# A change to a kernel

A Trainium2 kernel in raw Bass. Each change is traced through the code before it is run; then its result is given, and at the end why.

## The inputs

From the reference program:

~~~python
kernel_name = 'mk_flamingo_gated_d1_seqx_r4_4389c5'
~~~

The reference program's inputs, by name, type and shape:

~~~text
x: float32 [8, 256, 256]
ctx_1024: float32 [8, 256, 256]
mask_BxS2_bf1: bool [8, 256]
mask_BxSxS2_bf1: bool [8, 256, 256]
g_xattn: float32 [1]
g_ffn: float32 [1]
L0_xattn_Wq: float32 [256, 256]
L0_xattn_Wk: float32 [256, 256]
L0_xattn_Wv: float32 [256, 256]
L0_xattn_Wo: float32 [256, 256]
L0_xattn_bo: float32 [256]
L0_ffn_clip_x: float32 [1]
L0_ffn_clip_down: float32 [1]
L0_ffn_w_gate: float32 [704, 256]
L0_ffn_w_up: float32 [704, 256]
L0_ffn_w_down: float32 [256, 704]
~~~

## The kernel

This version passes the check below. Parts that the changes do not touch are left out, as marked.

~~~python
from contextlib import ExitStack
import concourse.bass as bass
from concourse import mybir
P = 128
ALU = mybir.AluOpType
ACT = mybir.ActivationFunctionType
AX = mybir.AxisListType
F32 = mybir.dt.float32
BF16 = mybir.dt.bfloat16
U8 = mybir.dt.uint8
MAGIC = 12582912.0
QMAX = 127.0
MASKED = 1e30
EPS = 1e-5
class Chain:
    def __init__(self, engine, sem):
        self.engine, self.sem, self.base, self.n = engine, sem, 0, 0
    def then(self, instruction):
        instruction.then_inc(self.sem, 1)
        self.n += 1
        return self.base + self.n
    def wait(self):
        self.engine.wait_ge(self.sem, self.base + self.n)
    def step(self, instruction):
        self.then(instruction)
        self.wait()
    def loop(self, i, per_iteration):
        self.before = self.base + self.n
# ... lines 29 to 33 left out
def flamingo_block(nc, x, ctx_in, mask_rows, mask_full, g_xattn, g_ffn, Wq, Wk, Wv, Wo, bo,
                   clip_x, clip_down, w_gate, w_up, w_down, out):
    B, S, E = x.shape
    I = w_gate.shape[0]
    H = 16
    D = E // H
    EC = E // P
    QC = S // P
    NT = B * QC
    T = B * S
    IC = -(-I // P)
    ILAST = I - (IC - 1) * P
    GROUPS = H // 4
    TERM_GROUPS = ((0, 3, 0), (3, 2, 1), (5, 1, 2))
    HI, MID, LO = (0, 2), (1, 1), (2, 0)
# ... lines 49 to 63 stand in the diff
    scratch = nc.dram_tensor("qk_parts", (B, 2, 3, E, S), BF16).ap()
    x_dram = x.rearrange("b (c p) e -> p (b c) e", p=P)
    ctx_dram = ctx_in.rearrange("b (c p) e -> p (b c) e", p=P)
    out_dram = out.rearrange("b (c p) e -> p (b c) e", p=P)
    with ExitStack() as stack:
        def sb(name, shape, dt=F32):
            return stack.enter_context(nc.sbuf_tensor(name, shape, dt))
        def pb(name, shape, dt=F32):
            return stack.enter_context(nc.psum_tensor(name, shape, dt))
        def sem(name):
            return stack.enter_context(nc.semaphore(name))
        x_rows = sb("x_rows", [P, NT, E])
        w_t = sb("w_t", [P, 4, EC, E])
        v_all = sb("v_all", [P, NT, E])
        v_cur = sb("v_cur", [P, 2, QC, H, 2 * D])
        mask_u8 = sb("mask_u8", [P, NT, S], U8)
        mask_bias = sb("mask_bias", [P, NT, S], BF16)
        wgu_rows = sb("wgu_rows", [P, 2, IC, E])
        wd_rows = sb("wd_rows", [P, EC, I])
        wgu_b = sb("wgu_b", [P, 2, IC, E], BF16)
        wd_b = sb("wd_b", [P, EC, I], BF16)
        wgu_t = sb("wgu_t", [P, 2, EC, IC * P], BF16)
        wd_t = sb("wd_t", [P, IC, E], BF16)
        ident_f = sb("ident_f", [P, P])
        ident_b = sb("ident_b", [P, P], BF16)
        ones_f = sb("ones_f", [P, P])
        tg_bo = sb("tg_bo", [P, E])
        wd_scale = sb("wd_scale", [P, E])
        wd_diag = sb("wd_diag", [P, EC, P])
# ... lines 93 to 99 stand in the diff
        newton = sb("newton", [P, 3, QC])
        minus_half = sb("minus_half", [P, QC])
        stats2 = sb("stats2", [P, QC, 6])
# ... lines 103 to 121 left out
        words = 2 * H * S // 2
        q_st = big[:, 0:words].bitcast(BF16).rearrange("p (a h s) -> p a h s", a=2, h=H)
        k_st = big[:, words:2 * words].bitcast(BF16).rearrange("p (a h s) -> p a h s", a=2, h=H)
        ctx_rows = big[:, 2 * words:2 * words + 2 * QC * E].rearrange("p (a c e) -> p a c e", a=2, c=QC)
        p_buf = big[:, 2 * words:2 * words + HH * QC * S].rearrange("p (h c s) -> p h c s", h=HH, c=QC)
        h_all = big[:, :].rearrange("p (c t) -> p c t", c=IC)
        arena = sb("arena", [P, 8192])
        used = [0]
        def part(size, first=False):
            used[0] = size if first else used[0] + size
            assert used[0] <= 8192
            return arena[:, used[0] - size:used[0]]
        w_rows = part(4 * EC * E, True).rearrange("p (w c e) -> p w c e", w=4, c=EC)
        xn = part(2 * QC * E).rearrange("p (a c e) -> p a c e", a=2, c=QC)
        xn_t = part(2 * EC * S).rearrange("p (a n) -> p a n", a=2)
# ... lines 137 to 144 stand in the diff
        xq_t = part(EC * T // 2).bitcast(BF16).rearrange("p (c t) -> p c t", c=EC)
        silu = part(3 * CW).rearrange("p (a t) -> p a t", a=3)
        up_scaled = part(CW)
        h_round = wgu_rows[:].rearrange("p g c e -> p (g c e)").rearrange(
            "p (a c t) -> p a c t", a=CT, c=IC)
        hq = part(IC * T // 2, True).bitcast(BF16).rearrange("p (c t) -> p c t", c=IC)
        bank_a = pb("bank_a", [P, 2, 512])
        bank_b = pb("bank_b", [P, 4, 512])
        bank_o = pb("bank_o", [P, 512])
        bank_m = pb("bank_m", [P, 512])
        spare = (bank_o, bank_m)
        x_in = [sem(f"x_in{p}") for p in range(2)]
        c_in = [sem(f"c_in{p}") for p in range(2)]
        w_in = [sem(f"w_in{w}") for w in range(4)]
        ffn_w_in, mask_in, pad_in, small_in = sem("ffn_w_in"), sem("mask_in"), sem("pad_in"), sem("small_in")
        parts_out = [sem(f"parts_out{p}") for p in range(2)]
        stack_in = [[sem(f"stack_in{p}{h}") for h in range(2)] for p in range(2)]
# ... lines 162 to 168 stand in the diff
        all_ready, full_counted, full_ready = sem("all_ready"), sem("full_counted"), sem("full_ready")
        stats_done, rstd_done, xn_ready = sem("stats_done"), sem("rstd_done"), sem("xn_ready")
        xt_done, ct_done = sem("xt_done"), sem("ct_done")
# ... lines 172 to 177 left out
        wq_tr, wq_ready = sem("wq_tr"), sem("wq_ready")
        diag_ready, diag_done, wd_scale_ready = sem("diag_ready"), sem("diag_done"), sem("wd_scale_ready")
        a_done, max_done = sem("a_done"), sem("max_done")
# ... lines 181 to 189 stand in the diff
        rs2_ready, amax_part, amax_spread, scale_ready = (
            sem("rs2_ready"), sem("amax_part"), sem("amax_spread"), sem("scale_ready"))
        poison_sum, x_over_scale, last_hat = sem("poison_sum"), sem("x_over_scale"), sem("last_hat")
# ... lines 193 to 203 left out
        def tiles(b):
            return slice(QC * b, QC * b + QC) if isinstance(b, int) else bass.ds(b * QC, QC)
        def tile(t):
            return slice(t, t + 1) if isinstance(t, int) else bass.ds(t, 1)
# ... lines 208 to 215 stand in the diff
            if b >= 2:
                queue.wait_ge(ct_done, b - 1)
            queue.dma_start(ctx_rows[:, b % 2], ctx_dram[:, tiles(b)]).then_inc(c_in[b % 2], 16)
# ... lines 219 to 226 left out
        def pairs(engine, first, last, step):
            with engine.Fori(0, (last - first + 1) // 2) as i:
                step(i * 2 + first, first % 2, i)
                step(i * 2 + (first + 1), 1 - first % 2, i)
        @block.sync
        def _(sp):
# ... lines 233 to 259 left out
            def stack_load(b, p, half):
# ... lines 261 to 263 left out
                for at, n, k in TERM_GROUPS:
                    sp.dma_start(q_st[at * D:(at + n) * D, p, h], parts_of[0][0:n * D, h]).then_inc(done, 16)
# ... lines 266 to 272 left out
            for b in range(B):
# ... lines 274 to 282 left out
                if 2 <= b <= 5:
                    first, half = divmod(b - 2, 2)
                    sp.wait_ge(parts_out[first], 32)
# ... lines 286 to 288 left out
            def step(b, p, i=None, ahead=True, after=True):
                max_rows(b, p, 1)
                if after:
                    sp.wait_ge(s_done, H * b + HH)
# ... lines 293 to 295 left out
                if after:
                    sp.wait_ge(s_done, H * b + H)
# ... lines 298 to 312 left out
        def _(pool):
            chain = Chain(pool, pool_chain)
            pool.memset(ident_f[:], 0.0).then_inc(idents, 1)
            pool.memset(ident_b[:], 0.0).then_inc(idents, 1)
            pool.wait_ge(idents, 2)
            for m in (ident_f, ident_b):
# ... lines 319 to 324 left out
            def rstd(y, var, v, t, out):
# ... lines 326 to 328 left out
                chain.step(pool.tensor_tensor(t, v, y, ALU.mult))
                chain.step(pool.tensor_tensor(v, t, y, ALU.mult))
                alone(pool)
                chain.step(pool.tensor_scalar(t, v, -0.5, 1.5, ALU.mult, ALU.add))
                alone(pool)
                return pool.tensor_tensor(out, y, t, ALU.mult)
# ... lines 335 to 351 left out
            with pool.Fori(0, 2) as i:
                chain.loop(i, 10)
# ... lines 354 to 359 stand in the diff
                                 v_all[:, tiles(b)].rearrange("p c (h d) -> p c h d", h=H)).then_inc(v_ready, 1)
            def max_split(b, half):
                pool.wait_ge(mf_done, 2 * b + half + 1)
# ... lines 363 to 370 left out
            def hat(b):
                pool.wait_ge(v_ready, b + 1)
                pool.wait_ge(rs2_ready, b + 2)
                for c in range(QC):
                    t = tile(b * QC + c)
                    done = pool.tensor_scalar(v_all[:, t].squeeze(1), x_rows[:, t].squeeze(1), mv2_now[:, c, 0:1],
                                              rs2[:, t], ALU.subtract, ALU.mult)
                done.then_inc(hat_done, 1)
            def step(b, p, i=None, first=False, early=False, ahead=True):
                if not first:
                    pool.wait_ge(max_in[1], 32 * b)
                max_split(b, 1)
                pool.tensor_tensor(x_rows[:, tiles(b)], x_rows[:, tiles(b)],
                                   tg_bo[:].unsqueeze(1).to_broadcast([P, QC, E]), ALU.add
                                   ).then_inc(x_res_ready, 1)
                if ahead:
                    if not first:
                        pool.wait_ge(pv_done, GROUPS * b)
# ... lines 389 to 391 left out
                if ahead:
                    pool.wait_ge(max_in[0], 32 * (b + 1))
                    max_split(b + 1, 0)
                if not first:
# ... lines 396 to 414 left out
            pool.wait_ge(pv_done, GROUPS * B)
# ... lines 416 to 438 left out
        def _(act):
# ... lines 440 to 444 left out
            def weight_copy(n):
                act.wait_ge(w_tr, n + 1)
                src = spare[n % 2][:].rearrange("p (c f) -> p c f", c=EC)
                if n < 2:
                    for c in range(EC):
                        done = act.activation(w_t[:, n, c].rearrange("p (d h) -> p d h", d=D),
                                              src[:, c].rearrange("p (h d) -> p d h", d=D), ACT.Copy)
                else:
                    done = act.activation(w_t[:, n], src, ACT.Copy)
                done.then_inc(w_ready, 1)
            def xt_copy(b, p):
                act.wait_ge(xt_done, b + 1)
                act.activation(xn_t[:, p], bank_b[:, p], ACT.Copy).then_inc(xn_t_ready, 1)
            def project(b, p, j, ahead=True, pieces=(0, 0, 0), middle=None):
                for w, done in enumerate((q_done, k_done)):
# ... lines 460 to 462 left out
                    act.activation(parts[:, p, w, HI[w]], bank_a[:, w], ACT.Copy).then_inc(hi_done, 1)
# ... lines 464 to 467 left out
                for w in range(2):
                    act.wait_ge(res_done, 2 * b + w + 3)
                    act.activation(parts[:, p, w, MID[w]], resid[:, p, w], ACT.Copy).then_inc(mid_done, 1)
                    if w == 0:
                        act.wait_ge(v_done, b + 1)
                        act.activation(v_all[:, tiles(b)], bank_o[:].rearrange("p (c e) -> p c e", c=QC), ACT.Copy
                                       ).then_inc(v_stored, 1)
                if ahead:
                    xt_copy(b + 2, p)
                round_weights(pieces[1], pieces[2])
            for n in range(2):
                weight_copy(n)
            xt_copy(0, 0)
            weight_copy(2)
            xt_copy(1, 1)
            act.wait_ge(consts, 3)
            def max_copy(b, half, start=False):
                act.wait_ge(mt_done, 2 * b + half + 1)
                if not start:
                    act.wait_ge(mp_done, 2 * b + half - 1)
                act.activation(max_f[:, half], bank_m[0:HH, 0:S], ACT.Copy).then_inc(mf_done, 1)
# ... lines 489 to 491 left out
            def round_weights(first, last):
                if last > first:
                    act.wait_ge(w_scaled, 1)
                for rows, n, r in weight_pieces[first:last]:
                    act.activation(rows, rows, ACT.Identity, scale=w_inv[0:r, n:n + 1], bias=magic[0:r]
                                   ).then_inc(w_rounded, 1)
            def mask_biases(b):
                act.wait_ge(mask_in, 16)
                t = bass.ds(b * (2 * QC), 2 * QC)
                act.activation(mask_bias[:, t], mask_u8[:, t], ACT.Identity, scale=MASKED, bias=minus_masked[:]
# ... lines 502 to 504 left out
                mask_biases(b)
            pairs(act, 0, 3, project_and_mask)
# ... lines 507 to 516 stand in the diff
                act.wait_ge(s_done, H * b + h + 1)
                if not (start and h < HH):
# ... lines 519 to 533 stand in the diff
                if n < 6:
                    g, c = n // 3, 2 * (n % 3)
                    w = min(2 * P, I - c * P)
                    act.activation(wgu_t[:, g, :, c * P:c * P + w],
                                   bank[:, 0:2 * EC * P].rearrange("p (k f) -> p k f", k=EC)[:, :, 0:w],
                                   ACT.Copy).then_inc(wq_ready, 1)
                elif n < 9:
                    c = 2 * (n - 6)
                    w = 2 if n < 8 else 1
                    act.activation(wd_t[:, c:c + w], bank[:, 0:w * E].rearrange("p (c e) -> p c e", c=w),
# ... lines 544 to 563 stand in the diff
                        ffn_weights(h - HH)
            step(0, 0, first=True)
# ... lines 566 to 576 stand in the diff
            for c in range(QC):
                t = (B - 1) * QC + c
                done = act.activation(v_all[:, t], v_all[:, t], ACT.Copy, scale=rs2[:, t:t + 1])
            done.then_inc(last_hat, 1)
            act.wait_ge(scale_ready, 1)
            def xq_copy(n):
                act.wait_ge(xq_tr, n + 1)
                act.activation(xq_t[:, :, bass.ds(n * CW, CW)],
                               bank_m[:].bitcast(BF16).rearrange("p (k t) -> p k t", k=EC), ACT.Copy
                               ).then_inc(xq_t_ready, 1)
            def silus(n, copy=True):
                for c in range(IC):
# ... lines 589 to 592 left out
                    act.activation(silu[0:r, c % 3], bank_b[0:r, c % 3], ACT.Silu,
                                   scale=w_scale_x[0:r, c:c + 1]).then_inc(silu_done, 1)
                    if c in POOL_CHUNKS:
                        act.wait_ge(up_done, u + 1)
                        act.activation(up_scaled[:], bank_a[:, 0], ACT.Copy, scale=w_scale_x[:, IC + c:IC + c + 1]
# ... lines 598 to 600 left out
            act.activation(xq[:, 1].rearrange("p t e -> p (t e)"), hats(1), ACT.Identity, scale=INV_X, bias=magic[:]
# ... lines 602 to 607 left out
            with act.Fori(0, NCH) as n:
                for q in range(CT):
                    t = n * CT + q
                    act.wait_ge(y_free, t + 1)
                    act.activation(h_round[:, q], h_all[:, :, bass.ds(t * P, P)], ACT.Identity,
                                   scale=INV_H, bias=magic[:]).then_inc(y_rounded, 1)
        @block.vector
        def _(dve):
            chain = Chain(dve, dve_chain)
            dve.memset(v_cur[:, :, :, :, D:2 * D], 1.0).then_inc(consts, 1)
# ... lines 618 to 622 left out
            def stats(b, p, j):
# ... lines 624 to 627 left out
                chain.wait()
# ... lines 629 to 641 left out
            def maxima(b, p, h, bank):
                dve.wait_ge(a_done, H * b + h + 1)
# ... lines 644 to 674 left out
            stats(2, 0, 1)
# ... lines 676 to 686 left out
            chain.wait()
# ... lines 688 to 690 left out
            chain.step(dve.tensor_tensor(poison[:], mask_sum[:], bank_m[:, 0:NT], ALU.min))
            dve.tensor_copy(full_rows[:], bank_m[:, NT:NT + 1]).then_inc(full_ready, 1)
            dve.wait_ge(tanhs, 2)
            dve.tensor_scalar(tg_bo[:], tg_bo[:], TG[:, 0:1], None, ALU.mult).then_inc(tg_ready, 1)
            chain.step(dve.tensor_scalar(EXPC, EXPC, 1.0, None, ALU.add))
            chain.then(dve.reciprocal(SIG, EXPC))
            chain.step(dve.reciprocal(poison[:], poison[:]))
            chain.step(dve.tensor_scalar(poison[:], poison[:], 0.0, None, ALU.mult))
# ... lines 699 to 701 left out
            chain.step(dve.tensor_scalar(w_scale[:], w_amax[:], 1.0 / QMAX, None, ALU.mult))
            dve.reciprocal(w_inv[:], w_scale[:]).then_inc(w_scaled, 1)
            project(5, 1, 2, st=False)
            def project_and_maxima(b, p, first):
                for w in range(2):
                    maxima(0, 0, first + 2 * w, bank_b[:, 2 * w])
                    maxima(0, 0, first + 2 * w + 1, bank_b[:, 2 * w + 1])
                    dve.wait_ge(hi_done, 2 * b + w + 1)
                    dve.tensor_tensor(resid[:, p, w], bank_a[:, w], parts[:, p, w, HI[w]], ALU.subtract
                                      ).then_inc(res_done, 1)
                for h in range(first + 4, first + HH):
# ... lines 713 to 728 stand in the diff
                for c in range(QC):
                    t = tile(b * QC + c)
                    done = dve.scalar_tensor_tensor(x_rows[:, t].squeeze(1), bank_m[:, c * E:(c + 1) * E],
                                                    gate_x[:, t], x_rows[:, t].squeeze(1), ALU.mult, ALU.add)
                done.then_inc(x2_done, 1)
            def row_stats(b, c):
                dve.wait_ge(x2_done, b + 1)
                alone(dve)
                chain.then(dve.bn_stats(stats2[:, c], x_rows[:, tile(b * QC + c)]))
            def row_means(b):
                chain.wait()
                if isinstance(b, int):
                    dve.wait_ge(rs2_ready, b + 1)
                    if b:
                        dve.wait_ge(hat_done, b)
                else:
                    dve.wait_ge(hat_done, b)
                alone(dve)
                for c in range(QC):
                    done = dve.bn_aggr(mv2_now[:, c], stats2[:, c])
                done.then_inc(means_done, 1)
            def row_maxima(b):
                dve.wait_ge(hat_done, b + 1)
                dve.tensor_reduce(row_max[:, tiles(b)], v_all[:, tiles(b)], axis=AX.X, op=ALU.max,
                                  apply_absolute_value=True).then_inc(row_done, 1)
            def last_row_maxima():
                dve.wait_ge(means_done, B)
                dve.wait_ge(v_ready, B)
                for c in range(QC):
                    chain.then(dve.tensor_scalar(v_all[:, (B - 1) * QC + c], x_rows[:, (B - 1) * QC + c], mv2_now[:, c, 0:1], None,
                                                 ALU.subtract))
                chain.wait()
                dve.tensor_reduce(row_max[:, tiles(B - 1)], v_all[:, tiles(B - 1)], axis=AX.X, op=ALU.max, apply_absolute_value=True
                                  ).then_inc(row_done, 1)
            def whole_weights(u):
                ranges = ((wgu_b[:, :, 0:IC - 1], wgu_rows[:, :, 0:IC - 1]),
                          (wgu_b[0:ILAST, :, IC - 1], wgu_rows[0:ILAST, :, IC - 1]), (wd_b[:], wd_rows[:]))
                if u == 0:
                    dve.wait_ge(w_rounded, 2 * IC + EC)
                    for whole, rounded in ranges:
                        chain.then(dve.tensor_scalar(whole, rounded, -MAGIC, None, ALU.add))
                if u == 2:
                    chain.wait()
                    for whole, _ in ranges:
                        done = dve.tensor_scalar(whole, whole, QMAX, -QMAX - 1, ALU.min, ALU.max)
                    done.then_inc(w_whole, 1)
                if u == 3:
                    for c in range(EC):
                        done = dve.tensor_scalar(wd_diag[:, c], ident_f[:], w_scale[:, 2 * IC + c:2 * IC + c + 1],
                                                 None, ALU.mult)
                    done.then_inc(diag_ready, 1)
            def other(what, b, p):
                if what == "residual":
                    residual(b)
                elif what == "means":
# ... lines 784 to 793 stand in the diff
                        other(what, of, q)
                    if h == H - 2 and not early:
                        row_maxima(b - 2)
                    if ahead:
# ... lines 798 to 803 stand in the diff
                chain.loop(i, 12)
                step(i * 2 + 2, 0)
                step(i * 2 + 3, 1)
# ... lines 807 to 816 stand in the diff
            chain.then(dve.tensor_tensor(SIG[:, 0:1], SIG[:, 0:1], PALL, ALU.add))
            dve.tensor_copy(wd_scale[:], bank_o[:, 0:E]).then_inc(wd_scale_ready, 1)
            dve.wait_ge(rs2_ready, B + 1)
            dve.wait_ge(row_done, B)
            last = slice((B - 1) * QC, B * QC)
            chain.step(dve.tensor_tensor(row_max[:, last], row_max[:, last], rs2[:, last], ALU.mult))
            dve.tensor_reduce(TMP, row_max[:], axis=AX.X, op=ALU.max).then_inc(amax_part, 1)
            dve.wait_ge(amax_spread, 1)
            chain.step(dve.tensor_reduce(AMAX, bank_m[:, 0:P], axis=AX.X, op=ALU.max))
            chain.step(dve.tensor_scalar(S_X, AMAX, SIG[:, 0:1], 1.0 / QMAX, ALU.mult, ALU.mult))
            dve.reciprocal(INV_X, S_X).then_inc(scale_ready, 1)
            dve.wait_ge(scale_ready, 1)
            def quantise(n, a):
                dve.wait_ge(xq_tr, n)
                if isinstance(n, int):
# ... lines 832 to 834 left out
                chain.then(dve.tensor_scalar(xq_b[:], xq[:, tile(a)].squeeze(1), -MAGIC, QMAX, ALU.add, ALU.min))
            def clip():
                chain.wait()
                dve.tensor_scalar(xq_b[:], xq_b[:], -QMAX - 1, None, ALU.max).then_inc(xq_ready, 1)
            chain.step(dve.tensor_scalar(xq[:, 0].rearrange("p t e -> p (t e)"), hats(0), INV_X, MAGIC, ALU.mult, ALU.add))
            chain.then(dve.tensor_scalar(xq_b[:], xq[:, 0], -MAGIC, QMAX, ALU.add, ALU.min))
            chain.then(dve.tensor_scalar(w_scale_x[:], w_scale[:, 0:2 * IC], S_X, None, ALU.mult))
# ... lines 842 to 846 left out
            def h_maximum(n, c):
# ... lines 848 to 852 left out
                chain.then(dve.tensor_reduce(h_max[0:r, tile(u)], h_all[0:r, c, bass.ds(n * CW, CW)], axis=AX.X, op=ALU.max,
                                             apply_absolute_value=True))
            def products(n, ahead=False):
                for c, maxima_of in zip(DVE_CHUNKS, ((), (0,), (2, 1), (3,))):
# ... lines 857 to 859 left out
                    dve.scalar_tensor_tensor(h_all[0:r, c, bass.ds(n * CW, CW)], up_banks[c % 3][0:r],
                                             w_scale_x[0:r, IC + c:IC + c + 1], silu[0:r, c % 3],
                                             ALU.mult, ALU.mult).then_inc(h_done, 1)
# ... lines 863 to 876 left out
            chain.wait()
# ... lines 878 to 880 left out
            chain.step(dve.tensor_scalar(S_H, HMAX, SIG[:, 1:2], 1.0 / QMAX, ALU.mult, ALU.mult))
            dve.reciprocal(INV_H, S_H).then_inc(h_scale_ready, 1)
            chain.step(dve.tensor_scalar(OUT_S, S_H, TG[:, 1:2], None, ALU.mult))
            chain.then(dve.tensor_scalar(wd_scale[:], wd_scale[:], OUT_S, None, ALU.mult))
            def whole(b):
# ... lines 886 to 889 left out
                def clip_tile(i):
                    t = slice(i * P, (i + 1) * P)
# ... lines 892 to 902 left out
            def scale_down(b):
                if b == 0:
                    chain.wait()
                dve.wait_ge(down_done, b + 1)
                dve.tensor_tensor(v_all[:, tiles(b)], bank_b[:, b % 4].rearrange("p (c e) -> p c e", c=QC),
                                  wd_scale[:].unsqueeze(1).to_broadcast([P, QC, E]), ALU.mult
# ... lines 909 to 918 left out
        @block.tensor
        def _(pe):
# ... lines 921 to 931 stand in the diff
                for k in range(EC):
                    for c in range(QC):
                        done = tr(bank_b[:, p, k * S + c * P:k * S + (c + 1) * P],
                                  xn[:, p, c, k * P:(k + 1) * P], ident_f[:])
                done.then_inc(xt_done, 1)
                pe.wait_ge(c_in[p], 16 * j + 16)
                for k in range(EC):
                    for c in range(QC):
                        done = tr(bank_b[:, 2 + p, k * S + c * P:k * S + (c + 1) * P],
                                  ctx_rows[:, p, c, k * P:(k + 1) * P], ident_f[:])
                done.then_inc(ct_done, 1)
            def max_tr(b, p, half, used):
                pe.wait_ge(*used)
                pe.wait_ge(max_done, H * b + HH * (half + 1))
                for c in range(QC):
                    done = tr(bank_m[0:HH, c * P:(c + 1) * P], neg_max[:, p, c, HH * half:HH * (half + 1)],
                              ident_f[:])
                done.then_inc(mt_done, 1)
                return mf_done, 2 * b + half + 1
            def early_scores(h, masked):
                if h % HH == 0:
                    pe.wait_ge(stack_in[0][h // HH], 96)
# ... lines 954 to 960 left out
                for c in range(QC):
                    to = bank_b[:, h % 4, c * S:(c + 1) * S]
                    done = mm(to, q_st[0:KR, 0, h, c * P:(c + 1) * P], k_st[0:KR, 0, h], start=True, stop=not masked)
                    if masked:
                        done = mm(to, ident_b[:], mask_bias[:, c], start=False, stop=True)
                done.then_inc(a_done, 1)
            def project(b, p, j, ahead=True, between=None):
                for w, (src, ready, done) in enumerate(((xn_t, xn_t_ready, q_done), (ctx_t, ctx_t_ready, k_done))):
                    pe.wait_ge(ready, b + 1)
                    pe.wait_ge(res_done, 2 * b + w + 1)
                    for f in range(EC):
                        for k in range(EC):
                            last = mm(bank_a[:, w, f * S:(f + 1) * S], w_t[:, w, k, f * P:(f + 1) * P],
                                      src[:, p, k * S:(k + 1) * S], start=(k == 0), stop=(k == EC - 1))
# ... lines 975 to 979 left out
                for c in range(QC):
                    for k in range(EC):
                        last = mm(bank_o[:, c * E:(c + 1) * E], ctx_t[:, p, k * S + c * P:k * S + (c + 1) * P],
# ... lines 983 to 987 left out
                if ahead:
                    x_tr(b + 2, p, j + 1)
            weight_tr(0)
            weight_tr(1)
            x_tr(0, 0, 0)
            pe.wait_ge(w_ready, 1)
            weight_tr(2)
            x_tr(1, 1, 0)
            pe.wait_ge(w_ready, 3)
# ... lines 997 to 1007 stand in the diff
            def project_and_scores(b, p, j, first, masked):
# ... lines 1009 to 1015 stand in the diff
            def ffn_weights(n):
                if n == 0:
                    pe.wait_ge(w_whole, 1)
                    pe.wait_ge(max_done, B * H)
                bank = bank_b[:, n % 2].bitcast(BF16)
                if n >= 2:
                    pe.wait_ge(wq_ready, n - 1)
                if n < 6:
                    g = n // 3
                    for k in range(EC):
                        for a in range(2):
                            c = 2 * (n % 3) + a
                            r = P if c < IC - 1 else ILAST
                            done = tr(bank[:, (2 * k + a) * P:(2 * k + a) * P + r],
                                      wgu_b[0:r, g, c, k * P:(k + 1) * P], ident_b[0:r, 0:r])
                else:
                    cs = ((0, 1), (2, 3), (4,), (5,))[n - 6]
                    for a, c in enumerate(cs):
                        r = P if c < IC - 1 else ILAST
                        for f in range(EC):
                            done = tr(bank[0:r, a * E + f * P:a * E + (f + 1) * P],
                                      wd_b[:, f, c * P:c * P + r], ident_b[:])
                done.then_inc(wq_tr, 1)
            def attend(masked):
                def scores_for_max(b, p, j, h):
                    if h % HH == 0:
                        pe.wait_ge(stack_in[p][h // HH], 96 * j + 96)
                    pe.wait_ge(max_done, H * b + h - 3)
                    for c in range(QC):
                        to = bank_b[:, h % 4, c * S:(c + 1) * S]
                        done = mm(to, q_st[0:KR, p, h, c * P:(c + 1) * P], k_st[0:KR, p, h], start=True,
                                  stop=not masked)
                        if masked:
                            done = mm(to, ident_b[:], mask_bias[:, tile(b * QC + c)].squeeze(1), start=False, stop=True)
                    done.then_inc(a_done, 1)
                def scores_for_exp(b, p, h, start=False):
                    if h % HH == 0:
                        pe.wait_ge(max_in[h // HH], 32 * b + 32)
                    if not (start and h < 2):
                        pe.wait_ge(exp_done, H * b + h - 1)
                    for k in range(QC):
                        to = bank_a[:, h % 2, k * S:(k + 1) * S]
                        done = mm(to, k_st[0:KM, p, h, k * P:(k + 1) * P], q_st[0:KM, p, h], start=True,
                                  stop=not masked)
                        for c in range(QC if masked else 0):
                            done = mm(to[:, c * P:(c + 1) * P],
                                      mask_bias[:, tile(b * QC + c), k * P:(k + 1) * P].squeeze(1), ident_b[:],
                                      start=False, stop=(c == QC - 1))
                    done.then_inc(s_done, 1)
                def product_with_v(b, p, g, start=False):
# ... lines 1066 to 1097 stand in the diff
                                      start=(f == 0), stop=(f == EC - 1))
                    done.then_inc(wo_done, 1)
                    return x2_done, b + 1
                def other(what, b, p, used, start=False):
                    if what == "max_tr":
# ... lines 1103 to 1115 stand in the diff
                        scores_for_exp(b, p, h, first)
                        if ahead:
                            scores_for_max(b + 1, 1 - p, j + p, h)
                        for what, of, q in at_head(PE_AT, h, b, p, first, ahead):
# ... lines 1120 to 1129 stand in the diff
                pe.wait_ge(res_done, 2 * B + 2)
                pe.wait_ge(v_stored, B + 1)
                used = step(0, 0, 0, (mf_done, 1), first=True)
                with pe.Fori(0, 3) as i:
                    b = i * 2 + 1
# ... lines 1135 to 1147 stand in the diff
            with pe.Else():
                attend(True)
            pe.wait_ge(*used)
            def spread(to, column):
                return tr(to, column.to_broadcast([P, P]), ident_f[:])
            pe.wait_ge(diag_ready, 1)
            pe.wait_ge(poison_sum, 1)
            mm(bank_o[:, 0:E], ones_f[:], wd_diag[:].rearrange("p c e -> p (c e)"), start=True, stop=True)
            spread(bank_o[:, E:E + P], PSUM_).then_inc(diag_done, 1)
            pe.wait_ge(wq_ready, 10)
            pe.wait_ge(amax_part, 1)
            spread(bank_m[:, 0:P], TMP).then_inc(amax_spread, 1)
            pe.wait_ge(wd_scale_ready, 1)
            def xq_transpose(n):
                pe.wait_ge(xq_ready, n + 1)
                bank = bank_m[:].bitcast(BF16)
                for k in range(EC):
                    for t in range(CT):
                        done = tr(bank[:, k * CW + t * P:k * CW + (t + 1) * P], xq_b[:, t, k * P:(k + 1) * P],
# ... lines 1167 to 1170 left out
            def gate_up(n, ahead=True):
                pe.wait_ge(xq_t_ready, n + 1)
                for c in range(IC):
                    r, u = (P if c < IC - 1 else ILAST), n * IC + c
                    for g, (to, free, done) in enumerate((
# ... lines 1176 to 1179 left out
                        for k in range(EC):
                            last = mm(to, wgu_t[:, g, k, c * P:c * P + r], xq_t[:, k, bass.ds(n * CW, CW)],
                                      start=(k == 0), stop=(k == EC - 1))
                        last.then_inc(done, 1)
                    if ahead and c == 2:
# ... lines 1185 to 1189 left out
            spread(bank_m[:, 0:P], TMP2).then_inc(amax_spread, 1)
# ... lines 1191 to 1224 left out
~~~

## The check

Each version is built for the chip and then run in the instruction-level simulator with its race detector on. The run must end, and the outputs must be finite and agree with the reference within bounds. A version can fail by a data race, a semaphore race, a deadlock, NaN or inf, wrong values, a read of memory that it has not written, or a refusal by the build. The simulator fills memory that was never written with NaN and refuses most reads of bytes that still belong to an earlier tile. The race detector takes semaphore waits and drains, with what follows from them, as order. Queue order serves between TensorE's matmuls and transposes, except in the row-tile case below; on another engine it does not order a compute instruction's write after an earlier compute instruction's read, whatever the distance. It also counts as data races, when nothing orders them, two engines on one PSUM bank and 32-partition quadrant, reads included; two matmuls from different row tiles of one tiling mode into one bank and quadrant; and two Pool instructions in which different Q7 cores both read or both write the same 16 partitions, the cores being counted from each operand's start partition. A wait on an engine's compute instruction covers its earlier compute instructions. Most reads of SBUF or PSUM bytes last written under another tensor's name are refused, padding included.

## Change 1, to the kernel above

~~~diff
--- before.py
+++ after.py
@@ -49,15 +49,14 @@
     KR = 6 * D
     KM = KR + 2
     HH = H // 2
+    NB = S // 32
     NCH = 4
     CW = T // NCH
     CT = CW // P
-    PE_AT = {("pv", 3): H + 1, "max_tr": 1, ("back", 3): H + 3, ("pv", 0): 5, "att_tr": H + 5, "out": H + 7,
-             ("pv", 1): 9, "next_max_tr": 9, ("back", 0): 11, ("pv", 2): 13, ("back", 1): 13, ("back", 2): H}
-    DVE_AT = {("rec", 0): 12, ("div", 0): 13, ("rec", 1): 14, ("div", 1): 14, ("rec", 2): H, ("div", 2): H + 1,
-              ("div", 3): H + 5, ("rec", 3): H + 4, "residual": H + 8, ("stats", 0): H + 10, ("stats", 1): H + 11,
-              "means": H + 12}
-    ACT_AT = {("ot", 3): H + 1, "max": 1, ("ot", 0): 7, "att": H + 5, ("ot", 1): 11, "next_max": 9, ("ot", 2): 13}
+    PE_AT = {"max_tr": 1, ("pv", 1): H + 1, "out": H + 7, ("pv", 0): 9, "next_max_tr": 9}
+    DVE_AT = {("turn", 1): H + 2, ("rec", 1): H + 3, ("scale", 1): H + 4, ("back", 1): H + 5, "residual": H + 9,
+              ("turn", 0): 10, ("rec", 0): 11, ("scale", 0): 12, ("back", 0): 13,
+              ("stats", 0): H + 10, ("stats", 1): H + 11, "means": H + 12}
     POOL_CHUNKS, DVE_CHUNKS = (1, 4), (0, 2, 3, 5)
     SCALE = float(D) ** -0.5
     assert E == 2 * P and S == 2 * P and D == 16 and CW == 512
@@ -93,7 +92,7 @@
         neg_max = sb("neg_max", [P, 2, QC, H])
         max_f = sb("max_f", [HH, 2, S])
         max_parts = sb("max_parts", [HH, 2, 2, S], BF16)
-        rec = sb("rec", [P, 2, QC, 4])
+        rec = sb("rec", [P, 2, NB])
         stats1 = sb("stats1", [P, 2, QC, 6])
         mv1 = sb("mv1", [P, 2, QC, 2])
         rs1 = sb("rs1", [P, 2, QC])
@@ -137,8 +136,8 @@
         ctx_t = part(2 * EC * S).rearrange("p (a n) -> p a n", a=2)
         parts = part(2 * 2 * 3 * EC * S // 2).bitcast(BF16).rearrange("p (a w k n) -> p a w k n", a=2, w=2, k=3)
         resid = sb("resid", [P, 2, 2, EC * S])
-        o_t = part(2 * S, True).rearrange("p (a s) -> p a s", a=2)
-        att = part(2 * QC * E).rearrange("p (a c e) -> p a c e", a=2, c=QC)
+        turned = part(2 * S, True).rearrange("p (g j r) -> p g j r", g=2, j=NB)
+        att = part(S).rearrange("p (j g d) -> p j g d", j=NB, g=2)
         att_t = part(EC * S).rearrange("p (c s) -> p c s", c=EC)
         xq = part(2 * CT * E, True).rearrange("p (a t e) -> p a t e", a=2, t=CT)
         xq_b = part(CT * E // 2).bitcast(BF16).rearrange("p (t e) -> p t e", t=CT)
@@ -162,7 +161,7 @@
         max_in = [sem(f"max_in{h}") for h in range(2)]
         stored = sem("stored")
         idents, consts, ones_rows = sem("idents"), sem("consts"), sem("ones_rows")
-        w_tr, w_ready = sem("w_tr"), sem("w_ready")
+        w_tr, w_ready, wo_ordered = sem("w_tr"), sem("w_ready"), sem("wo_ordered")
         tanhs, tg_ready = sem("tanhs"), sem("tg_ready")
         mask_ready, pad_ready = sem("mask_ready"), sem("pad_ready")
         gate_ready, carrier = sem("gate_ready"), sem("carrier")
@@ -181,9 +180,8 @@
         mt_done, mf_done, mp_done = sem("mt_done"), sem("mf_done"), sem("mp_done")
         s_done, exp_done = sem("s_done"), sem("exp_done")
         v_ready = sem("v_ready")
-        pv_done, ot_done = sem("pv_done"), sem("ot_done")
-        ot_tr, nrm_done = sem("ot_tr"), sem("nrm_done")
-        at_tr, at_done = sem("at_tr"), sem("at_done")
+        pv_done, turn_done = sem("pv_done"), sem("turn_done")
+        at_done = sem("at_done")
         wo_done, x_res_ready, x2_done = sem("wo_done"), sem("x_res_ready"), sem("x2_done")
         means_done, hat_done = sem("means_done"), sem("hat_done")
         row_done = sem("row_done")
@@ -208,8 +206,6 @@
         def at_head(places, h, b, p, first=False, ahead=True):
             return [(what, b - 1, 1 - p) if at >= H else (what, b, p) for what, at in places.items()
                     if at == h + H and not first or at == h and (ahead or "next" not in what)]
-        def leftover(places):
-            return [what for what, at in sorted(places.items(), key=lambda x: x[1]) if at >= H]
         def w_load(queue, n, w):
             queue.dma_start(w_rows[:, n], w.rearrange("(c p) e -> p c e", p=P)).then_inc(w_in[n], 16)
         def ctx_load(queue, b):
@@ -354,6 +350,14 @@
                 project(i * 2, 0)
                 project(i * 2 + 1, 1)
             chain.end(2)
+            pool.wait_ge(w_in[3], 16)
+            pool.wait_ge(w_tr, 1)
+            for f in range(EC):
+                for k in range(EC):
+                    cols = slice(k * P, (k + 1) * P)
+                    done = pool.tensor_copy(w_rows[:, 0, f, cols].rearrange("p (n g d) -> p n g d", n=4, g=2),
+                                            w_rows[:, 3, f, cols].rearrange("p (g n d) -> p n g d", g=2, n=4))
+            done.then_inc(wo_ordered, 1)
             def v_copy(b, p):
                 alone(pool)
                 pool.tensor_copy(v_cur[:, p, :, :, 0:D],
@@ -507,10 +511,10 @@
             act.wait_ge(small_in, 80)
             act.activation(TG, G, ACT.Tanh).then_inc(tanhs, 1)
             act.activation(EXPC, CLIP, ACT.Exp, scale=-1.0).then_inc(tanhs, 1)
-            weight_copy(3)
             project(4, 0, 2)
             act.wait_ge(ffn_w_in, 80)
             project(5, 1, 2, pieces=(0, 1, 2))
+            weight_copy(3)
             project(6, 0, 3, ahead=False, pieces=(2, 3, 5))
             project(7, 1, 3, ahead=False, pieces=(5, 6, 8), middle=lambda: max_copy(0, 0, True))
             def exp(b, h, start):
@@ -519,15 +523,6 @@
                     act.wait_ge(pv_done, GROUPS * b + h // 4 - 1)
                 act.activation(p_buf[:, h % HH], bank_a[:, h % 2].rearrange("p (c s) -> p c s", c=QC), ACT.Exp,
                                scale=SCALE).then_inc(exp_done, 1)
-            def ot_copy(b, g, start=False):
-                act.wait_ge(pv_done, GROUPS * b + g + 1)
-                if not start:
-                    act.wait_ge(ot_tr, GROUPS * b + g - 1)
-                act.activation(o_t[:, g % 2], bank_o[:, 0:S], ACT.Copy).then_inc(ot_done, 1)
-            def att_copy(b):
-                act.wait_ge(at_tr, b + 1)
-                act.activation(att_t[:], bank_m[:].rearrange("p (c s) -> p c s", c=EC), ACT.Copy
-                               ).then_inc(at_done, 1)
             def ffn_weights(n):
                 act.wait_ge(wq_tr, n + 1)
                 bank = bank_b[:, n % 2].bitcast(BF16)
@@ -544,20 +539,15 @@
                                    ACT.Copy).then_inc(wq_ready, 1)
                 else:
                     act.activation(wd_t[0:ILAST, IC - 1], bank[0:ILAST, 0:E], ACT.Copy).then_inc(wq_ready, 1)
-            def other(what, b, start=False):
-                if what == "max":
-                    max_copy(b, 1, start)
-                elif what == "next_max":
-                    max_copy(b + 1, 0)
-                elif what == "att":
-                    att_copy(b)
-                else:
-                    ot_copy(b, what[1], start and what[1] < 2)
             def step(b, p, i=None, first=False, ahead=True):
+                if not first:
+                    max_copy(b, 1)
                 for h in range(H):
+                    if ahead and h == HH:
+                        max_copy(b + 1, 0)
                     exp(b, h, first)
-                    for what, of, _ in at_head(ACT_AT, h, b, p, first, ahead):
-                        other(what, of, first)
+                    if first and h == 1:
+                        max_copy(b, 1, True)
                     if h == 3 and 1 <= b < 7:
                         round_weights(b + 7, b + 8)
                     if not ahead and h >= HH:
@@ -566,11 +556,8 @@
             for b in range(1, 7):
                 step(b, b % 2)
             step(7, 1, ahead=False)
-            for what in leftover(ACT_AT):
-                other(what, 7)
-                if what == ("ot", 3):
-                    ffn_weights(8)
-                    ffn_weights(9)
+            ffn_weights(8)
+            ffn_weights(9)
             act.activation(scal[:, 21:22], magic[:], ACT.Silu)
             act.wait_ge(rs2_ready, B + 1)
             act.wait_ge(row_done, B)
@@ -713,16 +700,23 @@
                     maxima(0, 0, h, bank_b[:, h % 4])
             project_and_maxima(6, 0, 0)
             project_and_maxima(7, 1, HH)
-            rows = bank_m[:, 0:QC * P].rearrange("p (c h x) -> p c h x", c=QC, h=4)
-            def reciprocals(b, g):
-                dve.wait_ge(ot_tr, GROUPS * b + g + 1)
-                chain.then(dve.reciprocal(rec[:, g % 2], rows[:, :, :, D]))
-            def divide(b, p, g):
+            def turn(b, pair, g=slice(0, 2)):
+                dve.wait_ge(pv_done, GROUPS * b + 2 * pair + g.stop)
+                done = dve.transpose(turned[:, g].rearrange("p g j r -> p (g j r)"), bank_o[:, g.start * S:g.stop * S])
+                done.then_inc(turn_done, 1)
+            def reciprocals(b, pair, g=slice(0, 2), turns=1):
+                dve.wait_ge(turn_done, 2 * b + pair + turns)
+                chain.then(dve.reciprocal(rec[:, g], turned[:, g, :, D]))
+            def scale_heads(g=slice(0, 2)):
                 chain.wait()
-                dve.tensor_tensor(att[:, p, :, 4 * D * g:4 * D * (g + 1)].rearrange("p c (h d) -> p c h d", h=4),
-                                  rows[:, :, :, 0:D],
-                                  rec[:, g % 2].unsqueeze(3).to_broadcast([P, QC, 4, D]), ALU.mult
-                                  ).then_inc(nrm_done, 1)
+                chain.then(dve.tensor_tensor(att[:, :, g].rearrange("p j g d -> p g j d"), turned[:, g, :, 0:D],
+                                             rec[:, g].unsqueeze(3).to_broadcast([P, g.stop - g.start, NB, D]),
+                                             ALU.mult))
+            def back(b, pair):
+                chain.wait()
+                if pair == 0 and not (isinstance(b, int) and b == 0):
+                    dve.wait_ge(wo_done, b)
+                dve.transpose(att_t[:, pair], att[:].rearrange("p j g d -> p (j g d)")).then_inc(at_done, 1)
             def residual(b):
                 dve.wait_ge(x_res_ready, b + 1)
                 dve.wait_ge(wo_done, b + 1)
@@ -784,10 +778,14 @@
                     row_means(b)
                 elif what[0] == "stats":
                     row_stats(b, what[1])
+                elif what[0] == "turn":
+                    turn(b, what[1])
                 elif what[0] == "rec":
                     reciprocals(b, what[1])
+                elif what[0] == "scale":
+                    scale_heads()
                 else:
-                    divide(b, p, what[1])
+                    back(b, what[1])
             def step(b, p, first=False, early=False, ahead=True):
                 for h in range(H):
                     for what, of, q in at_head(DVE_AT, h, b, p, first):
@@ -798,6 +796,10 @@
                         maxima(b + 1, 1 - p, h, bank_b[:, h % 4])
                     elif h % 2:
                         whole_weights(h // 2)
+                    if not ahead and h == H - 1:
+                        turn(b, 1, slice(0, 1))
+                        reciprocals(b, 1, slice(0, 1))
+                        scale_heads(slice(0, 1))
             step(0, 0, first=True, early=True)
             step(1, 1, early=True)
             with dve.Fori(0, 2) as i:
@@ -807,10 +809,15 @@
             chain.end(2)
             step(6, 0)
             step(7, 1, ahead=False)
-            for what in leftover(DVE_AT):
-                if what == "residual":
-                    row_maxima(B - 2)
-                other(what, 7, 1)
+            turn(7, 1, slice(1, 2))
+            reciprocals(7, 1, slice(1, 2), turns=2)
+            scale_heads(slice(1, 2))
+            back(7, 1)
+            row_maxima(B - 2)
+            residual(7)
+            row_stats(7, 0)
+            row_stats(7, 1)
+            row_means(7)
             last_row_maxima()
             dve.wait_ge(diag_done, 1)
             chain.step(dve.tensor_reduce(PALL, bank_o[:, E:E + P], axis=AX.X, op=ALU.add))
@@ -921,11 +928,15 @@
             mm, tr = nc.tensor.matmul, nc.tensor.transpose
             pe.wait_ge(idents, 4)
             def weight_tr(n):
-                pe.wait_ge(w_in[n], 16)
+                if n < 3:
+                    pe.wait_ge(w_in[n], 16)
+                else:
+                    pe.wait_ge(wo_ordered, 1)
+                rows = w_rows[:, n % 3]
                 for k in range(EC):
                     for f in range(EC):
                         done = tr(spare[n % 2][:, k * E + f * P:k * E + (f + 1) * P],
-                                  w_rows[:, n, f, k * P:(k + 1) * P], ident_f[:])
+                                  rows[:, f, k * P:(k + 1) * P], ident_f[:])
                 done.then_inc(w_tr, 1)
             def x_tr(b, p, j):
                 pe.wait_ge(xn_ready, b + 1)
@@ -997,11 +1008,9 @@
             with pe.Fori(0, 2) as i:
                 project(i * 2, 0, i)
                 project(i * 2 + 1, 1, i)
-            weight_tr(3)
             project(4, 0, 2)
             pe.wait_ge(pad_ready, 1)
             pe.wait_ge(all_ready, 1)
-            pe.wait_ge(w_ready, 4)
             tr(bank_m[:, 0:NT], pad_f[:], ident_f[0:NT, 0:NT])
             mm(bank_m[:, NT:NT + 1], ones_f[:], mask_all[:], start=True, stop=True).then_inc(full_counted, 1)
             project(5, 1, 2)
@@ -1009,7 +1018,7 @@
                 def scores(n):
                     early_scores(first + n, masked)
                     if first and n == 1:
-                        max_tr(0, 0, 0, (full_ready, 1))
+                        max_tr(0, 0, 0, (w_ready, 4))
                 project(b, p, j, ahead=False, between=scores)
                 for n in range(6, HH):
                     scores(n)
@@ -1066,32 +1075,17 @@
                     if g == 0:
                         pe.wait_ge(v_ready, b + 1)
                     pe.wait_ge(exp_done, H * b + 4 * g + 4)
-                    if not start:
-                        pe.wait_ge(ot_done, GROUPS * b + g)
+                    if g % 2 == 0 and not start:
+                        pe.wait_ge(turn_done, 2 * b + g // 2)
                     for k in range(QC):
                         for n in range(4):
                             h = 4 * g + n
-                            done = mm(bank_o[n * 2 * D:(n + 1) * 2 * D, 0:S], v_cur[:, p, k, h],
+                            done = mm(bank_o[n * 2 * D:(n + 1) * 2 * D, g % 2 * S:(g % 2 + 1) * S], v_cur[:, p, k, h],
                                       p_buf[:, h % HH, k], start=(k == 0), stop=(k == QC - 1))
                     done.then_inc(pv_done, 1)
-                def back_tr(b, g, used):
-                    pe.wait_ge(*used)
-                    pe.wait_ge(ot_done, GROUPS * b + g + 1)
-                    for c in range(QC):
-                        done = tr(bank_m[:, c * P:(c + 1) * P], o_t[:, g % 2, c * P:(c + 1) * P], ident_f[:])
-                    done.then_inc(ot_tr, 1)
-                    return nrm_done, GROUPS * b + g + 1
-                def att_tr(b, p, used):
-                    pe.wait_ge(*used)
-                    for f in range(EC):
-                        for c in range(QC):
-                            done = tr(bank_m[:, f * S + c * P:f * S + (c + 1) * P],
-                                      att[:, p, c, f * P:(f + 1) * P], ident_f[:])
-                    done.then_inc(at_tr, 1)
-                    return at_done, b + 1
                 def project_out(b, used):
                     pe.wait_ge(*used)
-                    pe.wait_ge(at_done, b + 1)
+                    pe.wait_ge(at_done, 2 * b + 2)
                     for c in range(QC):
                         for f in range(EC):
                             done = mm(bank_m[:, c * E:(c + 1) * E], att_t[:, f, c * P:(c + 1) * P], w_t[:, 3, f],
@@ -1103,13 +1097,10 @@
                         return max_tr(b, p, 1, used)
                     if what == "next_max_tr":
                         return max_tr(b + 1, 1 - p, 0, used)
-                    if what == "att_tr":
-                        return att_tr(b, p, used)
                     if what == "out":
                         return project_out(b, used)
-                    if what[0] == "back":
-                        return back_tr(b, what[1], used)
-                    product_with_v(b, p, what[1], start and what[1] == 0)
+                    for g in range(2 * what[1], 2 * what[1] + 2):
+                        product_with_v(b, p, g, start and g == 0)
                     return used
                 def step(b, p, j, used, first=False, ahead=True):
                     for h in range(H):
@@ -1120,10 +1111,11 @@
                             used = other(what, of, q, used, first)
                         if not ahead and h >= H // 2:
                             ffn_weights(h - H // 2)
+                        if not ahead and h == H - 2:
+                            product_with_v(b, p, 2)
                     return used
                 def last_used(b):
-                    at, what = max((at, what) for what, at in PE_AT.items() if what[0] == "back" and at < H)
-                    return nrm_done, GROUPS * (b - 1) + what[1] + 1
+                    return mf_done, 2 * b + 1
                 project_and_scores(6, 0, 3, 0, masked)
                 project_and_scores(7, 1, 3, HH, masked)
                 pe.wait_ge(ones_rows, 1)
@@ -1135,13 +1127,13 @@
                     used = step(b, 1, i, last_used(b))
                     used = step(b + 1, 0, i + 1, used)
                 used = step(7, 1, 3, last_used(7), ahead=False)
-                for what in leftover(PE_AT):
-                    used = other(what, 7, 1, used)
-                    if what == ("back", 3):
-                        ffn_weights(8)
-                        ffn_weights(9)
+                product_with_v(7, 1, 3)
+                ffn_weights(8)
+                ffn_weights(9)
+                used = project_out(7, used)
                 return used
             pe.wait_ge(full_ready, 1)
+            weight_tr(3)
             full = pe.value_load(full_rows[0:1, 0:1], min_val=0, max_val=P * S)
             with pe.If(full == P * S):
                 used = attend(False)
~~~

### Trace

1. Hunks in order.
- The PE/DVE place tables are rewritten, ACT_AT is removed, and NB = S//32 = 8.
- `rec` becomes [P,2,8].
- `turned`, `att` and `att_t` take arena floats 0..512, 512..768 and 768..1280.
- Semaphore `wo_ordered` is added. `ot_done`, `ot_tr`, `nrm_done` and `at_tr` are replaced by `turn_done`.
- `leftover` is removed.
- Pool copies Wo columns, permuted, from w_rows[:,3] into w_rows[:,0].
- ACT moves `weight_copy(3)`, drops `ot_copy` and `att_copy`, and places `max_copy` by hand.
- DVE gains `turn`, `reciprocals`, `scale_heads` and `back`, with a split turn for b=7.
- PE moves `weight_tr(3)`, puts two groups into the two halves of `bank_o`, drops the back transposes, and issues group 2 of b=7 early and group 3 after the step.

2. Does the head order still match Wo? P·V puts head n of a group on partitions 32n..32n+31, with d in rows 0..15 and the sum from row 16. A blockwise 32×32 transpose gives turned[32n+s', g, j, r] = O[n, r, g, 32j+s']. `turned[:, g, :, D]` is therefore the sum. att is (j, g, d) in 32-wide blocks, and the second transpose gives att_t[32n+16g+d, 32j+s']. The Pool copy maps "(g n d)" to "(n g d)" inside each 128-column chunk, which is the same row order. Values agree.

3. Are the Wo bytes ready and free? Pool waits `w_in[3]` 16 and `w_tr` 1, so the DMA has landed and PE has finished reading w_rows[:,0]. PE `weight_tr(3)` waits `wo_ordered` and reads `w_rows[:, 3 % 3]`. Its target is spare[1] = bank_m. DVE's last printed read there increments `full_ready`, which PE waits on just before. ACT `weight_copy(3)` waits w_tr 4, and `max_tr(0,0,0,(w_ready, 4))` protects bank_m afterwards and also orders w_t[:,3]. `turned` overwrites w_rows[:,0] only after pv_done, which comes later on PE.

4. Does ACT `max_copy(b,1)` at the head of step b deadlock? It needs mt_done 2b+2, from PE at h=1. PE reaches it through scores_for_exp(b,1), whose wait is exp_done 16b, met by the previous step. For b=0 the copy comes after exp(0,1), and the PE transpose at h=1 needs no later exp. `max_copy(b+1,0)` before exp(b,8) needs PE at h=9. scores_for_exp(b,9) waits exp_done 16b+8, which is exp(b,7), and both groups of pair 0 also need at most 16b+8. All reachable.

5. Do p_buf slots stay safe? exp(b,0) waits pv_done 4b-1, so group 2 of b-1 is finished; exp(b,4) waits 4b. exp(b,8) waits 4b+1, and PE issues that group at h=9. PE needs exp(b,8) done only at h=10. No cycle appears.

6. DVE hazards on its own buffers: `scale_heads` overwrites att after the previous `back` read it. Its chain.wait covers a reciprocal issued after that back, and so covers back as well. `turn` rewrites turned after a `back` whose chain.wait covered the previous scaling. att_t is rewritten only after back(b,0) waits wo_done b. The loop count: two reciprocals, two scalings and two bn_stats make 6 per step, 12 per trip, equal to `chain.loop(i, 12)`.

7. Bank_m order: out at h=7 needs at_done 2b, given by back(b-1,1) at DVE h=5. The next max_tr at h=9 needs x2_done b, from the residual at DVE h=9. That needs maxima only to h=8, whose scores PE has already issued. Neither side is stuck. `last_used(b)` gives mf_done 2b+1, what the preceding next_max_tr returns.

8. Bank_o in ordinary steps: PE writes groups 2q and 2q+1 into halves 0 and 1. `turn` waits pv_done 4b+2q+2, so both are complete. The next even group waits turn_done 2b+g//2: for b=3, g=0 that is 6, after both turns of b=2; for g=2 it is 7. The odd group follows its even one on PE. The one-bank group starts are sequential, so no partial sum is lost.

9. Bank_o in b=7, where pair 1 is split. PE at h=14 issues `product_with_v(b, p, 2)`, after waiting turn_done 15, and raises pv_done to 31. DVE at h=15 runs `turn(b, 1, slice(0, 1))`: it waits 28+2+1 = 31, reads bank_o[:, 0:256] on all four quadrants, and raises turn_done to 16. After the step PE runs `product_with_v(7, 1, 3)`, writing bank_o[:, 256:512], the same 2 KiB bank and the same quadrants. Its guard is `if g % 2 == 0 and not start`, false for g=3. Only exp_done 112+16 = 128 remains.

10. Is there an indirect order from that DVE read to the group 3 write? exp(7,15) on ACT waits s_done 128 and pv_done 28+3-1 = 30. scores_for_exp(7,15) waits exp_done 126. PE's ffn_weights(7) waits wq_ready 6, incremented by ACT after wq_tr. ACT's waits in that stretch lead to PE. w_whole was awaited back at n=0. None includes turn_done 16 or a DVE increment that follows the early turn. Nor does DVE wait for group 3 before reading; that would be pv_done 32. The pair is unordered both ways. Disjoint columns do not help: the Trainium skill's PSUM page says a collision is by bank and quadrant, whatever the address. The hazard is in step(7), in either mask branch.

11. After that point: turn(7,1,slice(1,2)) waits pv_done 32, reciprocals wait 14+1+2 = 17, and back raises at_done to 16, which project_out(7) awaits. The tail completes. For the new DVE operand, an fp32 transpose reading one PSUM bank into SBUF, the skill names no prohibition on PSUM input; VectorE may read PSUM. Some lines around the Pool tail are left out, but the product_with_v wait list is printed whole.

12. Weighing: values, counters and arena reuse hold through step 8, and no deadlock shows. The one fault is the early half turn of b=7 against the group 3 matmuls in one PSUM bank, with no semaphore between DVE and PE. An order-based detector should report it on every schedule. The forecast is a data race by PSUM bank conflict on bank_o.

Verdict before the run: it fails with a data race (chance of passing: 8 in 100).

### Result

The version failed with a data race.

~~~text
PsumBankConflict: PSUM bank conflict (core 0): PE WRITE(bank_o) and the earlier DVE READ(bank_o) both use PSUM bank 6, partitions 0-31, and nothing orders them: the earlier instruction is DVE instruction #345 and engine PE is only synchronized with DVE instructions through #336.
Prior Instruction I-2535 : DVE StreamTranspose wait:S[pv_done]>=31 out=[dt.float32@arena_set:[[8192, 128], [1, 256]]] in=[dt.float32@bank_o_set:[[512, 128], [1, 256]]]  update:S[turn_done]++1
Current Instruction I-3918 :  PE Matmult wait:S[exp_done]>=128 out=[dt.float32@bank_o_set+256:[[512, 32], [1, 256]]] in=[dt.float32@big_set+10240:[[12288, 128], [1, 256]], dt.float32@v_cur_set+1408:[[2048, 128], [1, 32]]] start_tensor_calc=True stop_tensor_calc=False tile_size=(128, 32) tile_position=(0, 0) 
~~~

## Trying a fix

Steps 9 and 10 found it: DVE's half turn (pv_done>=31, turn_done to 16) reads bank_o, bank 6, while PE's group 3 matmul at columns +256 waits only exp_done>=128. PE must wait for turn_done 16 before that group.

~~~diff
--- before.py
+++ after.py
@@ -1128,4 +1128,5 @@
                     used = step(b + 1, 0, i + 1, used)
                 used = step(7, 1, 3, last_used(7), ahead=False)
+                pe.wait_ge(turn_done, 2 * B)
                 product_with_v(7, 1, 3)
                 ffn_weights(8)
~~~

The sixteenth turn_done increment is the early half turn's, so group 3 now follows that read. The seventeenth comes from a turn that waits pv_done 32, hence after the new wait. Both mask branches get it, and no loop count changes. The new risk is a cycle: DVE's row_maxima(5) precedes the half turn and needs hat_done 6 from Pool, whose order is partly left out. It likely runs before Pool waits for pv_done 32. Chance of passing: 87 in 100.

The patched version passed the check.

The run confirms that the added wait on `turn_done` 16 is enough for the simulator and its race detector in the input it ran; the patched version was not run on a chip. The patch cures the fault. It gives up the overlap of the early half turn with group 3's matmuls and with what PE issues after them, such as `ffn_weights(8)`; the reciprocals and scaling after that turn may still overlap the matmuls. The cycle feared through Pool, a guess at left-out lines, did not appear. No other printed place needs the same wait.

## Why change 1 failed

The rule is in the message and in the PSUM page of the Trainium skill: the conflict goes by bank and quadrant, not by address. The page measured a TensorE write beside a VectorE read raising `PSUM_COLLISION`, with wrong data for readers. A chip that overlaps these two would be harmed; how often it would is not run.

Before the change every group except the very first one (`start`) waited on `ot_done`.

The trace in hindsight. The forecast was right, by the real cause. Step 9 decided it, by counting `turn_done` and noting that the odd group skips its wait; step 10 closed the indirect paths.

Steps 9 and 10 hold. Recounted and right: 17 for the last `reciprocals`, 16 for `at_done`, 12 for `chain.loop`.

The patched version's pass settles, for the simulator and the input it ran, the doubts of steps 2 to 8 and 11: head order, the Wo bytes, `max_copy`, arena reuse and the DVE transpose out of PSUM. Step 3 used only the last printed read of `bank_m`, so it rested partly on left-out lines.

To carry over. When a consumer of a PSUM bank is split so that half is read before the other half is written, recheck every writer's guard for that bank: a wait placed only on the first group of a pair no longer covers the second, even at disjoint columns, where the two share a quadrant.
